# A change to a kernel

A Trainium2 kernel in raw Bass. Each change is traced through the code before it is run; then its result is given, and at the end why.

## The inputs

The reference program's inputs, by name, type and shape:

~~~text
x: float32 [16, 112, 112, 96]
L0_conv_qkv_w: float32 [96, 288]
L0_conv_qkv_b: float32 [288]
L0_conv_proj_w: float32 [96, 96]
L0_conv_proj_b: float32 [96]
L0_conv_rel_bias: float32 [169, 3]
L0_conv_ln1_g: float32 [96]
L0_conv_ln1_b: float32 [96]
L0_conv_ln2_g: float32 [96]
L0_conv_ln2_b: float32 [96]
L0_conv_fc1_w: float32 [96, 384]
L0_conv_fc1_b: float32 [384]
L0_conv_fc2_w: float32 [384, 96]
L0_conv_fc2_b: float32 [96]
L1_conv_dw_kernel: float32 [3, 3, 1, 96]
L1_conv_dw_bias: float32 [96]
L1_conv_pw_kernel: float32 [1, 1, 96, 96]
L1_conv_pw_bias: float32 [96]
L1_conv_gamma: float32 [96]
L1_conv_beta: float32 [96]
L1_conv_moving_mean: float32 [96]
L1_conv_moving_var: float32 [96]
~~~

## The kernel

This version passes the check below. Parts that the changes do not touch are left out, as marked.

~~~python
from contextlib import ExitStack
import numpy as np
import concourse.bass as bass
from concourse import mybir
ALU = mybir.AluOpType
ACT = mybir.ActivationFunctionType
F32 = mybir.dt.float32
AX_X = mybir.AxisListType.X
WS, SHIFT = 7, 3
NT = WS * WS
HW, C, HEADS = 112, 96, 3
HD = C // HEADS
NWIN = HW // WS
TOK = WS * HW
PT_ = WS * NWIN
HALF = TOK // 2
HID = 4 * C
MC = HID // 128
PAIRS = NWIN // 2
GROUPS = [(0, 3), (3, 3), (6, 2)]
HEAD_ORDER = ((0, 1, 2), (2, 0, 1))
HALVES = ((0, 4), (4, 3))
SCALE = float(HD) ** -0.5
LN_EPS, BN_EPS = 1e-4, 1e-3
MASKED = -100.0
MAP_W = HW + 2
AREA = 10
AREAS = 5
TOP_ROWS, LOW_ROWS = 5, 2
ACT_NORM = HALVES[0][1]
LOOP_FIRST = 6
BIAS_LOADS = NT + 1
KEYS = 4 * 16
UNROLL = 4
def swin_conv_kernel(nc, x, qkv_w, qkv_b, proj_w, proj_b, rel_bias_rt, ln1_g, ln1_b, ln2_g, ln2_b,
                     fc1_w, fc1_b, fc2_w, fc2_b, dw_kernel, dw_bias, pw_kernel, pw_bias, gamma, beta,
                     moving_mean, moving_var, eye, rolled_eye, mask, head_blocks, out):
    B = x.shape[0]
    NS = B * NWIN
    LOOPS = (NS - 3 - LOOP_FIRST) // UNROLL
    x_chunks = x.rearrange("b h (c j) f -> (b h c) (j f)", j=WS)
    out_rows = out.rearrange("b h w f -> (b h) w f")
    def nth(strip, tiles, tile):
        if isinstance(strip, int) and strip > NS - 1:
            return tiles * NS
        return tiles * strip + tile + 1
    def wait(eng, sem, count):
        if isinstance(count, int) and count <= 0:
            return
        eng.wait_ge(sem, count)
    def has(strip):
        return not isinstance(strip, int) or 0 <= strip < NS
    def start(value, most):
        if isinstance(value, int):
            return value
        return nc.s_assert_within(value, 0, most,
                                  skip_runtime_bounds_check_because="it follows from the strip's number")
    def steps(eng, step, first=-2):
        for t in range(first, LOOP_FIRST):
            step(t, t % UNROLL)
        with eng.Fori(0, LOOPS) as it:
            for u in range(UNROLL):
                step(it * UNROLL + (LOOP_FIRST + u), (LOOP_FIRST + u) % UNROLL)
        for t in range(LOOP_FIRST + UNROLL * LOOPS, NS + 4):
            step(t, t % UNROLL)
    def is_zero(value, period):
        return 1 - (value + period - 1) // period
    def area_of_strip(s):
        k = s % NWIN
        own = k % 2 + (k + 1) // NWIN + is_zero(s % (2 * NWIN), 2 * NWIN) * 3 \
            + is_zero((s + NWIN) % (2 * NWIN), 2 * NWIN) * 4
        return own * AREA
    def area_below_strip(s):
        k = (s + 1) % NWIN
        below = k % 2 + (k + 1) // NWIN + is_zero((s + 1) % (2 * NWIN), 2 * NWIN) * 4 \
            + is_zero((s + 1 + NWIN) % (2 * NWIN), 2 * NWIN) * 3
        return below * AREA
    with ExitStack() as ctx:
        def sb(name, *shape):
            return ctx.enter_context(nc.sbuf_tensor(name, list(shape), F32))
        def sem(name):
            return ctx.enter_context(nc.semaphore(name))
        ident = sb("ident", 128, 128)
        roll = sb("roll", PT_, PT_)
        heads = sb("heads", 128, 4, C)
        table = sb("table", 128, 2, PAIRS * HEADS, NT)
        wqkv = sb("wqkv", C, 2 * C + 4 * HD)
        wproj = sb("wproj", C + 1, C)
        w1 = sb("w1", C, HID)
        w2 = sb("w2", 128, MC, C)
        wpw = sb("wpw", C + 1, C)
        taps = sb("taps", C, 9)
        cols = sb("cols", C, 8)
        bqkv = sb("bqkv", C, 3)
        bfc1 = sb("bfc1", 128, MC)
        minus_half = sb("minus_half", 128, WS)
        table_load = sb("table_load", 1, 2)
        x_in = sb("x_in", PT_, 4, WS, C)
        xn = sb("xn", PT_, WS, C)
        x1 = sb("x1", PT_, WS, C)
        x1n = sb("x1n", PT_, WS, C)
        o_tile = sb("o_tile", HW, 2, WS, C)
        xT = sb("xT", C, NWIN, 64)
        qT = sb("qT", C, TOK + 16)
        kT = sb("kT", C, TOK)
        kbd = sb("kbd", C, HEADS + 1, TOK)
        prob = sb("prob", 128, PAIRS * HEADS, 64)
        vbd = sb("vbd", 128, 2, NWIN * C)
        probT = sb("probT", 128, 4, 3, 128)
        attnT = sb("attnT", C + 1, NT, NWIN)
        x1T = sb("x1T", C, TOK)
        hT = sb("hT", 128, MC, TOK)
        acc = sb("acc", C + 1, 2, WS, HW)
        ymap = sb("ymap", C, AREAS * AREA, MAP_W)
        smax = sb("smax", 128, PAIRS * HEADS)
        ssum = sb("ssum", 128, PAIRS * HEADS)
        srec = sb("srec", 128, PAIRS * HEADS)
        ln = [{name: sb(f"{name}{i}", PT_, *shape) for name, shape in
               (("stats", (WS, 6)), ("sum", (WS,)), ("diff", (WS,)), ("dev", (WS,)), ("between", (WS,)),
                ("within", (WS,)), ("minus_mean", (WS,)), ("var_eps", (WS,)), ("rstd", (WS,)),
                ("offset", (WS,)))} for i in (1, 2)]
        bank = [ctx.enter_context(nc.psum_tensor(f"bank{i}", [128, 512], F32)) for i in range(8)]
        const_loaded, rows_loaded = sem("const_loaded"), sem("rows_loaded")
        bias_loaded, row_moved = sem("bias_loaded"), sem("row_moved")
        pool_cleared, dve_set, pe_set, pool_set = sem("pool_cleared"), sem("dve_set"), sem("pe_set"), sem("pool_set")
        dve_cleared, row_step = sem("dve_cleared"), sem("row_step")
        x_loaded = [sem(f"x_loaded{i}") for i in range(4)]
        out_stored = [sem(f"out_stored{i}") for i in range(2)]
# ... lines 129 to 147 left out
        xn_rest, x1n_rest = sem("xn_rest"), sem("x1n_rest")
        bias0 = hT[:, 0, 0:HEADS * NT]
        maskt = hT[:, 1, 0:4 * NT].rearrange("p (a b m) -> p a b m", a=2, b=2)
        pw_raw = hT[0:C, 2, 0:C]
# ... lines 152 to 163 left out
        def _(sp):
# ... lines 165 to 172 left out
            ] + [(cols[:, i:i + 1], v.rearrange("(f u) -> f u", u=1))
                 for i, v in enumerate((ln1_g, ln1_b, ln2_g, ln2_b, fc2_b, dw_bias, gamma, moving_var))]
            for dst, src in const:
                sp.dma_start(dst, src).then_inc(const_loaded, 16)
            for dst, src in ((proj_b_row, proj_b), (pw_b_row, pw_bias), (beta_row, beta),
                             (mean_row, moving_mean)):
                sp.dma_start(dst, src.rearrange("(u f) -> u f", u=1)).then_inc(rows_loaded, 16)
            def load(t, phase):
                s = t + 3
                if not has(s):
                    return
                slot = (phase + 3) % UNROLL
                wait(sp, x1_ready, nth(t - 1, 2, 1))
                image, k = s // NWIN, s % NWIN
                first = (image * HW + k * WS + SHIFT) * NWIN
                wrapped = (image * HW + (k + 1) % NWIN * WS) * NWIN
                top = (WS - SHIFT) * NWIN
                dst = x_in[:, slot].rearrange("p j f -> p (j f)")
                sp.dma_start(dst[0:top], x_chunks[bass.ds(start(first, B * HW * NWIN - top), top)]).then_inc(x_loaded[slot], 16)
                sp.dma_start(dst[top:PT_], x_chunks[bass.ds(start(wrapped, B * HW * NWIN - (PT_ - top)), PT_ - top)]).then_inc(x_loaded[slot], 16)
            def spread_keys(t):
                if not has(t + 1):
                    return
                wait(sp, s_psum, nth(t, 3, 2))
                wait(sp, k_copied, nth(t + 1, 2, 1))
                for h, part in ((0, 1), (1, 2), (2, 0), (2, 3)):
                    hp = slice(h * HD, (h + 1) * HD)
                    sp.dma_start(kbd[hp, part, :], kT[hp, :]).then_inc(k_ready, 16)
            def store(t, phase):
                i = t - 4
                if not has(i):
                    return
                slot = phase % 2
                wait(sp, out_ready, nth(i, 2, 1))
                image, k = i // NWIN, (i + 1) % NWIN
                top = image * HW + k * WS + 2
                low = image * HW + (k + 1) % NWIN * WS
                for row, at, n in ((top, 0, TOP_ROWS), (low, TOP_ROWS, LOW_ROWS)):
                    sp.dma_start(out_rows[bass.ds(start(row, B * HW - n), n)].rearrange("r w f -> w r f"),
                                 o_tile[:, slot, at:at + n]).then_inc(out_stored[slot], 16)
            def step(t, phase):
                load(t, phase)
                spread_keys(t)
                store(t, phase)
            load(-3, 1)
            load(-2, 2)
            sp.wait_ge(dve_set, 6)
            sp.dma_start(wproj[C:C + 1], proj_row).then_inc(row_moved, 16)
            sp.wait_ge(dve_set, 11)
            sp.dma_start(wpw[C:C + 1], pw_row).then_inc(row_moved, 16)
            sp.wait_ge(pool_cleared, 1)
            side = 2 * WS - 1
            for jx in range(WS):
                for ry in range(WS):
                    n = jx * WS + ry
                    src = rel_bias_rt[:, WS - 1 - jx:side - jx, WS - 1 - ry:side - ry]
                    sp.dma_start(bias0[n:n + 1], src).then_inc(bias_loaded, 16)
            sp.wait_ge(bias_loaded, 16 * NT)
            sp.dma_start(bias0[64:64 + NT], bias0[0:NT]).then_inc(bias_loaded, 16)
            sp.wait_ge(dve_cleared, 1)
            steps(sp, step, first=-1)
            stores = [(NS + 1) // 2, NS // 2]
            sp.wait_ge(out_stored[1], 32 * stores[0])
            sp.wait_ge(out_stored[0], 32 * stores[1])
        @block.tensor
        def _(pe):
            pe.wait_ge(const_loaded, 16 * 20)
            pe.wait_ge(rows_loaded, 16 * 4)
            for i in range(3):
                pe.matmul(bank[0][0:C, i:i + 1], qkv_raw[:, i * C:(i + 1) * C], cols[:, 1:2], start=True, stop=True)
            for m in range(MC):
                pe.matmul(bank[1][:, m:m + 1], w1_raw[:, m * 128:(m + 1) * 128], cols[:, 3:4], start=True, stop=True)
            pe.matmul(bank[2][0:1, 0:C], cols[:, 5:6], pw_raw, start=True, stop=True).then_inc(pe_set, 1)
            pe.wait_ge(dve_set, 3)
            pe.matmul(bank[3][0:1, 0:C], bqkv[:, 2:3], wproj[0:C], start=True, stop=True).then_inc(pe_set, 1)
            pe.wait_ge(dve_set, 10)
            pe.matmul(bank[4][0:C, 0:C], ones, bn_diag, start=True, stop=True).then_inc(pe_set, 1)
            pe.wait_ge(dve_set, 12)
            pe.wait_ge(row_moved, 32)
            pe.wait_ge(pool_cleared, 2)
            pe.wait_ge(dve_cleared, 1)
            def scores(t):
                if not has(t):
                    return
                wait(pe, q_ready, nth(t, 2, 1))
                wait(pe, k_ready, KEYS * nth(t, 1, 0))
                for g, (first, n) in enumerate(GROUPS):
                    if g == 0:
                        wait(pe, xt_ready, nth(t + 1, 2, 1))
                    elif g == 1:
                        wait(pe, y_ready, nth(t - 2, 2, 1))
                    else:
                        wait(pe, ymap_ready, nth(t - 2, 2, 1))
                    for p in range(n):
                        for side in range(2):
                            w = 2 * (first + p) + side
                            mm = pe.matmul(bank[g][64 * side:64 * side + 64, p * HEADS * NT:(p + 1) * HEADS * NT],
                                           qT[:, w * NT:w * NT + 64],
                                           kbd[:, 1 - (first + p) % 2:4 - (first + p) % 2, w * NT:(w + 1) * NT],
                                           start=True, stop=True)
                    mm.then_inc(s_psum, 1)
            def queries_keys(t):
                if not has(t + 1):
                    return
                wait(pe, xt_ready, nth(t + 1, 2, 1))
                for u in range(2):
                    if u == 0:
                        wait(pe, pt_ready, nth(t - 1, 4, 1))
                    else:
                        wait(pe, ymap_ready, nth(t - 2, 2, 0))
                    pe.matmul(bank[3 + u][0:C, 0:HALF], wqkv[:, 0:C], xT[:, 8 * u:8 * u + 8, 0:NT],
                              start=True, stop=True).then_inc(q_psum, 1)
                for u in range(2):
                    if u == 0:
                        wait(pe, x1_ready, nth(t - 1, 2, 0))
                    else:
                        wait(pe, o_ready, nth(t - 1, 3, 1))
                    pe.matmul(bank[5 + u][0:C, 0:HALF], wqkv[:, C:2 * C], xT[:, 8 * u:8 * u + 8, 0:NT],
                              start=True, stop=True).then_inc(k_psum, 1)
            def values(t, tiles):
                if not has(t + 1):
                    return
                for i in tiles:
                    wait(pe, s_biased, nth(t, 3, i + 1))
                    for j in range(8):
                        for side in range(2):
                            rhs = wqkv[:, 2 * C + side * 2 * HD:2 * C + (side + 1) * 2 * HD]
                            mm = pe.matmul(bank[1 + i][64 * side:64 * side + 64, j * 2 * HD:(j + 1) * 2 * HD],
                                           xT[:, 8 * i + j], rhs, start=True, stop=True)
                    mm.then_inc(v_psum, 1)
            def turn_x1(t):
                if not has(t - 1):
                    return
                for i, (js, b) in enumerate(((range(4, 7), 0), (range(0, 4), 7))):
                    if i == 0:
                        wait(pe, x1n_rest, nth(t - 1, 1, 0))
                        wait(pe, s_biased, nth(t, 3, 0))
                    else:
                        wait(pe, x1n_ready, nth(t - 1, 1, 0))
                        wait(pe, x1_ready, nth(t - 1, 2, 1))
                    for a, j in enumerate(js):
                        mm = pe.transpose(bank[b][0:C, a * PT_:(a + 1) * PT_], x1n[:, j, :], ident[0:PT_, 0:PT_])
                    mm.then_inc(x1t_psum, 1)
            def hidden(t, half):
                if not has(t - 1):
                    return
                for i in range(MC * half, MC * (half + 1)):
                    m = i % MC
                    first, n = ((0, 4), (4, 3))[half]
# ... lines 322 to 329 left out
                    pe.matmul(bank[5 + i % 3][:, 0:n * PT_], w1[:, m * 128:(m + 1) * 128],
                              x1T[:, first * PT_:(first + n) * PT_], start=True, stop=True).then_inc(h_psum, 1)
            def second_layer(t):
                if not has(t - 1):
                    return
                for half, (first, n) in enumerate(((0, 4), (4, 3))):
# ... lines 336 to 341 left out
                    for a in range(n):
                        j = first + a
                        for m in range(MC):
                            mm = pe.matmul(bank[half][0:PT_, a * C:(a + 1) * C], hT[:, m, j * PT_:(j + 1) * PT_],
                                           w2[:, m, :], start=(m == 0), stop=(m == MC - 1))
                    mm.then_inc(y_psum, 1)
            def turn_probs(t, d):
                wait(pe, p_ready, nth(t, 3, (2 * d + 1) // 3))
# ... lines 350 to 357 left out
                for i, slot in enumerate((0, 4, 2)):
                    mm = pe.transpose(b[:, i * 128:(i + 1) * 128], prob[:, 6 * d + slot:6 * d + slot + 2, :], ident[:])
                mm.then_inc(pt_psum, 1)
            def weigh_values(t, phase, d):
                if d == 0:
# ... lines 363 to 370 left out
                for j in range(4):
                    w = 4 * d + j
                    at = (w % 8) * NT
                    side = 64 * (j % 2)
                    for h in range(HEADS):
                        mm = pe.matmul(b[h * HD:(h + 1) * HD, at:at + NT], v[:, w * C + h * HD:w * C + (h + 1) * HD],
                                       probT[:, d, j // 2 if h < 2 else 2, side:side + NT], start=True, stop=True)
                if d > 0:
                    mm.then_inc(o_psum, 1)
            def turn_x(t, i):
                if not has(t + 2):
# ... lines 382 to 389 left out
                for a, j in enumerate(js):
                    mm = pe.transpose(bank[b][0:C, a * PT_:(a + 1) * PT_], xn[:, j, :], perm)
                mm.then_inc(xt_psum, 1)
            def pointwise(t, phase):
                if not has(t - 4):
# ... lines 395 to 397 left out
                for i, ((first, n), b) in enumerate(zip(HALVES, (3, 4))):
# ... lines 399 to 401 left out
                    for a in range(n):
                        mm = pe.matmul(bank[b][0:HW, a * C:(a + 1) * C], acc[:, phase % 2, first + a, :], wpw[:],
                                       start=True, stop=True)
                    mm.then_inc(pw_psum, 1)
            def turn_y(t):
                if not has(t - 1):
                    return
                for i, (first, n, b) in enumerate(((0, 4, 4), (4, 3, 2))):
                    wait(pe, y_ready, nth(t - 1, 2, i))
                    wait(pe, pt_ready, nth(t, 4, i + 2))
                    if i == 0:
                        wait(pe, out_ready, nth(t - 4, 2, 1))
                    for a in range(n):
                        mm = pe.transpose(bank[b][0:C, a * PT_:(a + 1) * PT_], x1[:, first + a, :],
                                          ident[0:PT_, 0:PT_])
                    mm.then_inc(yt_psum, 1)
            def project(t):
                if not has(t):
                    return
                wait(pe, o_ready, nth(t, 3, 2))
                for i, (first, n, b) in enumerate(((0, 4, 5), (4, 3, 7))):
                    if i == 1:
                        wait(pe, xt_ready, nth(t + 2, 2, 0))
                    for a in range(n):
                        j = first + a
                        col = j - SHIFT if j >= SHIFT else j - SHIFT + WS
                        mm = pe.matmul(bank[b][0:PT_, a * C:(a + 1) * C],
                                       attnT[:, col * WS:(col + 1) * WS, :], wproj[:],
                                       start=True, stop=True)
                    mm.then_inc(proj_psum, 1)
            def step(t, phase):
                scores(t)
# ... lines 434 to 438 left out
                hidden(t, 1)
                pointwise(t, phase)
                second_layer(t)
                turn_x(t, 0)
                if has(t):
                    for d in range(3):
                        turn_probs(t, d)
                turn_x(t, 1)
                if has(t):
                    weigh_values(t, phase, 0)
                    turn_probs(t, 3)
                    for d in range(1, 4):
                        weigh_values(t, phase, d)
                turn_y(t)
                project(t)
            steps(pe, step)
        @block.scalar
        def _(act):
            act.wait_ge(dve_set, 12)
            act.wait_ge(pool_cleared, 2)
            act.wait_ge(dve_cleared, 1)
            def exps(t, g):
                if not has(t):
                    return
                first, n = GROUPS[g]
                wait(act, shifted, nth(t, 3, g))
                p = prob[:, HEADS * first:HEADS * (first + n), 0:NT]
                act.activation(p, p, ACT.Exp).then_inc(exp_done, 1)
            def queries(t):
                if not has(t + 1):
                    return
                wait(act, s_psum, nth(t, 3, 2))
                for u in range(2):
                    wait(act, q_psum, nth(t + 1, 2, u))
                    act.activation(qT[:, u * HALF:(u + 1) * HALF], bank[3 + u][0:C, 0:HALF], ACT.Identity,
                                   bias=bqkv[:, 0:1], scale=SCALE).then_inc(q_ready, 1)
            def keys(t):
                if not has(t + 1):
                    return
                wait(act, k_ready, KEYS * nth(t, 1, 0))
                for u in range(2):
                    wait(act, k_psum, nth(t + 1, 2, u))
                    act.activation(kT[:, u * HALF:(u + 1) * HALF], bank[5 + u][0:C, 0:HALF], ACT.Identity,
                                   bias=bqkv[:, 1:2]).then_inc(k_copied, 1)
            def outputs(t, phase):
                if not has(t - 4):
                    return
                slot = phase % 2
                wait(act, out_stored[slot], 32 * ((t - 4) // 2))
                for i, ((first, n), b) in enumerate(zip(HALVES, (3, 4))):
                    wait(act, pw_psum, nth(t - 4, 2, i))
                    act.copy(o_tile[:, slot, first:first + n],
                             bank[b][0:HW, 0:n * C].rearrange("p (r f) -> p r f", r=n)).then_inc(out_ready, 1)
            def normalise(which, s, dst, src, ready):
                b = ln[which]
                wait(act, scale_ready[which], nth(s, 1, 0))
                for j in range(ACT_NORM):
                    last = act.activation(dst[:, j], src[:, j], ACT.Identity, bias=b["offset"][:, j:j + 1],
                                          scale=b["rstd"][:, j:j + 1])
                last.then_inc(ready, 1)
            def x1_turned(t):
                if not has(t - 1):
                    return
                wait(act, h_psum, nth(t - 2, 6, 5))
                for i, (first, n, b) in enumerate(((4, 3, 0), (0, 4, 7))):
                    wait(act, x1t_psum, nth(t - 1, 2, i))
                    act.copy(x1T[:, first * PT_:(first + n) * PT_], bank[b][0:C, 0:n * PT_]).then_inc(x1t_ready, 1)
            def gelus(t):
                if not has(t - 1):
                    return
                act.activation(table_load[:, 1:2], table_load[:, 0:1], ACT.Gelu_apprx_tanh)
                wait(act, y_psum, nth(t - 2, 2, 1))
                for i in range(2 * MC):
                    half, m = i // MC, i % MC
                    first, n = ((0, 4), (4, 3))[half]
                    wait(act, h_psum, nth(t - 1, 6, i))
                    act.activation(hT[:, m, first * PT_:(first + n) * PT_], bank[5 + i % 3][:, 0:n * PT_],
                                   ACT.Gelu_apprx_tanh, bias=bfc1[:, m:m + 1]).then_inc(h_ready, 1)
            def probs_turned(t, tiles):
                if not has(t):
                    return
                wait(act, o_psum, nth(t - 1, 3, 2))
                for d in tiles:
                    wait(act, pt_psum, nth(t, 4, d))
                    act.copy(probT[:, d].rearrange("p i n -> p (i n)"), bank[(2, 3, 4, 2)[d]][:, 0:384])\
                        .then_inc(pt_ready, 1)
            def attention_out(t):
                if not has(t):
                    return
                wait(act, proj_psum, nth(t - 1, 2, 1))
                far = (WS - SHIFT) * WS
                dst = attnT[0:C].rearrange("p n w -> p w n")
                for u, (first, n, b) in enumerate(((0, 8, 5), (8, 4, 6), (12, 4, 7))):
                    wait(act, o_psum, nth(t, 3, u))
                    at = (first % 8) * NT
                    src = bank[b][0:C, at:at + n * NT].rearrange("p (w n) -> p w n", w=n)
                    act.copy(dst[:, first:first + n, 0:far], src[:, :, 0:far])
                    inner = min(n, NWIN - 1 - first)
                    last = act.copy(dst[:, first + 1:first + 1 + inner, far:], src[:, 0:inner, far:])
                    if inner < n:
                        last = act.copy(dst[:, 0, far:], src[:, inner, far:])
                    last.then_inc(o_ready, 1)
            def x_turned(t, i):
                if not has(t + 2):
                    return
                first, n, b = ((0, 4, 7), (4, 3, 0))[i]
                wait(act, v_psum, nth(t + 1, 2, 1))
                wait(act, xt_psum, nth(t + 2, 2, i))
                src = bank[b][0:C, 0:n * PT_].rearrange("p (n w) -> p n w", w=NWIN)
                dst = xT[:].rearrange("p w n -> p n w")[:, first * WS:(first + n) * WS, :]
                act.copy(dst, src).then_inc(xt_ready, 1)
            def into_map(t, phase):
                if not has(t - 1):
                    return
                s = t - 1
                wait(act, top_done, nth(t - 3, 9, 8))
                wait(act, low_done, nth(t - 3, 9, 8))
                area = area_of_strip(s)
                if phase == 0:
                    parts = [(0, 4, area + 2), (4, 3, area + 6 + (s % NWIN + 1) // NWIN)]
                else:
                    parts = [(0, 7, area + 2)]
                parts.append((5, 2, area_below_strip(s)))
                for i, ((first, n), b) in enumerate(zip(HALVES, (4, 2))):
                    wait(act, yt_psum, nth(s, 2, i))
                    src = bank[b][0:C, 0:n * PT_].rearrange("p (j r c) -> p j r c", j=n, r=WS)
                    for r0, nr, row in parts:
                        dst = ymap[:, bass.ds(start(row, AREAS * AREA - nr), nr), 1:1 + HW].rearrange("p r (c j) -> p j r c", j=WS)
                        last = act.activation(dst[:, first:first + n], src[:, :, r0:r0 + nr, :], ACT.Relu,
                                              bias=cols[:, 4:5])
                    last.then_inc(ymap_ready, 1)
            def step(t, phase):
                queries(t)
# ... lines 572 to 575 left out
                x1_turned(t)
                gelus(t)
                for g in range(3):
                    exps(t, g)
                if has(t + 2):
                    wait(act, xt_psum, nth(t + 1, 2, 1))
                    normalise(0, t + 2, xn, x_in[:, (phase + 2) % UNROLL], xn_ready)
                outputs(t, phase)
                probs_turned(t, range(0, 3))
                x_turned(t, 0)
                probs_turned(t, range(3, 4))
                x_turned(t, 1)
                attention_out(t)
                into_map(t, phase)
            steps(act, step)
        @block.vector
        def _(dve):
            dve.memset(attnT[C:C + 1], 1.0)
            dve.memset(acc[C:C + 1], 1.0)
            dve.memset(ones, 1.0).then_inc(dve_set, 1)
            dve.memset(xT[:], 0.0)
            dve.memset(kbd[:], 0.0)
            dve.memset(ymap[:], 0.0).then_inc(dve_cleared, 1)
            dve.wait_ge(const_loaded, 16 * 20)
            dve.wait_ge(rows_loaded, 16 * 4)
            dve.wait_ge(pe_set, 1)
            dve.tensor_tensor(bfc1[:], bank[1][:, 0:MC], bfc1[:], ALU.add).then_inc(dve_set, 1)
            dve.tensor_tensor(bqkv[:], bank[0][0:C, 0:3], bqkv[:], ALU.add).then_inc(dve_set, 1)
            dve.wait_ge(dve_set, 3)
            dve.tensor_scalar(bqkv[:, 0:1], bqkv[:, 0:1], SCALE, None, ALU.mult).then_inc(dve_set, 1)
            dve.tensor_scalar(wqkv[:, 0:2 * C], qkv_raw[:, 0:2 * C], cols[:, 0:1], None, ALU.mult)
            raw_heads = qkv_raw[:, 2 * C:3 * C].rearrange("p (h f) -> p h f", h=HEADS)
            v_heads = wqkv[:, 2 * C:].rearrange("p (h f) -> p h f", h=4)
            dve.tensor_scalar(v_heads[:, 0:2], raw_heads[:, 0:3:2], cols[:, 0:1], None, ALU.mult)
            dve.tensor_scalar(v_heads[:, 2:4], raw_heads[:, 1:3], cols[:, 0:1], None, ALU.mult)\
                .then_inc(dve_set, 1)
            dve.wait_ge(pe_set, 2)
            dve.tensor_tensor(proj_row, bank[3][0:1, 0:C], proj_b_row, ALU.add).then_inc(dve_set, 1)
            dve.tensor_scalar(w1[:], w1_raw, cols[:, 2:3], None, ALU.mult).then_inc(dve_set, 1)
            dve.tensor_scalar(var_eps, cols[:, 7:8], BN_EPS, None, ALU.add).then_inc(dve_set, 1)
            dve.wait_ge(pool_set, 1)
            dve.tensor_tensor(bn_factor, inv_std, cols[:, 6:7], ALU.mult).then_inc(dve_set, 1)
            dve.wait_ge(dve_set, 9)
            dve.tensor_scalar(bn_diag, ident[0:C, 0:C], bn_factor, None, ALU.mult).then_inc(dve_set, 1)
            dve.tensor_tensor(row_a, bank[2][0:1, 0:C], pw_b_row, ALU.add).then_inc(row_step, 1)
            dve.wait_ge(row_step, 1)
            dve.tensor_tensor(row_b, row_a, mean_row, ALU.subtract).then_inc(row_step, 1)
            dve.wait_ge(row_step, 2)
            dve.wait_ge(pe_set, 3)
            dve.tensor_tensor(row_a, row_b, bank[4][0:1, 0:C], ALU.mult).then_inc(row_step, 1)
            dve.wait_ge(row_step, 3)
            dve.tensor_tensor(pw_row, row_a, beta_row, ALU.add).then_inc(dve_set, 1)
            dve.tensor_tensor(wpw[0:C], bank[4][0:C, 0:C], pw_raw, ALU.mult).then_inc(dve_set, 1)
            dve.wait_ge(dve_set, 12)
            dve.wait_ge(dve_cleared, 1)
            dve.wait_ge(pool_cleared, 2)
            dve.wait_ge(row_moved, 32)
            def build_table():
                dve.wait_ge(bias_loaded, 16 * BIAS_LOADS)
                slots = table[:].rearrange("p l (q h) m -> p l q h m", h=HEADS)
                for last_strip in range(2):
                    for pairs, last_pair in ((range(0, PAIRS, 2), 0), (range(1, PAIRS - 2, 2), 0),
                                             (range(PAIRS - 1, PAIRS), 1)):
                        n = len(pairs)
                        m = maskt[:, last_strip, last_pair].unsqueeze(1).broadcast_to([128, n, NT])
                        for i, h in enumerate(HEAD_ORDER[pairs[0] % 2]):
                            b = bias0[:, h * NT:(h + 1) * NT].unsqueeze(1).broadcast_to([128, n, NT])
                            last = dve.tensor_tensor(slots[:, last_strip, pairs[0]:pairs[-1] + 1:2, i], b, m, ALU.add)
                last.then_inc(dve_set, 1)
                dve.wait_ge(dve_set, 13)
            def add_bias(t, phase, g):
                if not has(t):
                    return
                first, n = GROUPS[g]
                if g == 0:
                    wait(dve, pt_psum, nth(t - 1, 4, 3))
                wait(dve, s_psum, nth(t, 3, g))
                which = (t % NWIN + 1) // NWIN if phase == UNROLL - 1 else 0
                bias = (table[:, which] if isinstance(which, int) else table[:, bass.ds(start(which, 1), 1)].squeeze(1))
                dst = prob[:, HEADS * first:HEADS * (first + n), 0:NT]
                dve.tensor_tensor(dst,
                                  bank[g][:, 0:n * HEADS * NT].rearrange("p (a m) -> p a m", m=NT),
                                  bias[:, HEADS * first:HEADS * (first + n)],
                                  ALU.add).then_inc(s_biased, 1)
            def find_max(t, g):
                if not has(t):
                    return
                first, n = GROUPS[g]
                at = slice(HEADS * first, HEADS * (first + n))
                wait(dve, s_biased, nth(t, 3, g))
                dve.tensor_reduce(smax[:, at], prob[:, at, 0:NT], AX_X, ALU.max).then_inc(max_ready, 1)
            def add_up(t, g):
                if not has(t):
                    return
                first, n = GROUPS[g]
                at = slice(HEADS * first, HEADS * (first + n))
                wait(dve, exp_done, nth(t, 3, g))
                p = prob[:, HEADS * first:HEADS * (first + n), 0:NT]
                dve.tensor_reduce(ssum[:, at], p, AX_X, ALU.add).then_inc(sum_done, 1)
                wait(dve, sum_done, nth(t, 3, g))
                dve.reciprocal(srec[:, at], ssum[:, at]).then_inc(rec_ready, 1)
            def tap(t, phase, i):
# ... lines 678 to 681 left out
                top = area_below_strip(c) + 1 + dy
                low = top + TOP_ROWS + ((c + 1) % NWIN + 1) // NWIN
                if i == 0:
                    wait(dve, ymap_ready, nth(c + 1, 2, 1))
                    wait(dve, pw_psum, nth(t - 5, 2, 1))
                for row, at, n, done in ((top, 0, TOP_ROWS, top_done), (low, TOP_ROWS, LOW_ROWS, low_done)):
                    src = ymap[:, bass.ds(start(row, AREAS * AREA - n), n), dx:dx + HW]
                    dst = acc[0:C, (phase + 1) % 2, at:at + n, :]
                    if i == 0:
                        dve.tensor_scalar(dst, src, taps[:, 0:1], None, ALU.mult).then_inc(done, 1)
                    else:
                        wait(dve, done, nth(c, 9, i - 1))
                        dve.scalar_tensor_tensor(out=dst, in0=src, scalar=taps[:, i:i + 1], in1=dst,
                                                 op0=ALU.mult, op1=ALU.add).then_inc(done, 1)
            def values(t, phase, i):
                if not has(t + 1):
                    return
                wait(dve, o_psum, nth(t - 1, 3, 2))
                wait(dve, v_psum, nth(t + 1, 2, i))
                src = bank[1 + i][:].rearrange("p (g w h f) -> p g w h f", g=2, w=4, h=2)
                dst = vbd[:, (phase + 1) % 2, 8 * i * C:8 * (i + 1) * C].rearrange(
                    "p (g w h f) -> p g w h f", g=2, w=4, h=HEADS)
                dve.tensor_tensor(dst[:, :, :, 0:2].rearrange("p g w h f -> p (g w) h f"),
                                  src[:, :, :, 0].rearrange("p g w f -> p (g w) f").unsqueeze(2).broadcast_to([128, 8, 2, HD]),
                                  heads[:, 0, 0:2 * HD].rearrange("p (h f) -> p h f", h=2).unsqueeze(1).broadcast_to([128, 8, 2, HD]),
                                  ALU.mult)
                dve.tensor_tensor(dst[:, :, :, 2], src[:, :, :, 1],
                                  heads[:, :, 2 * HD:].unsqueeze(1).broadcast_to([128, 2, 4, HD]),
                                  ALU.mult).then_inc(v_ready, 1)
            def norm_stats(which, s, src, eps):
                b = ln[which]
                for j in range(WS):
                    last = dve.bn_stats(b["stats"][:, j], src[:, j])
                last.then_inc(stats_done[which], 1)
                st = b["stats"]
                wait(dve, stats_done[which], nth(s, 1, 0))
# ... lines 718 to 729 left out
            def norm_x(t, phase):
                if not has(t + 2):
                    return
                slot = (phase + 2) % UNROLL
                wait(dve, xn_ready, nth(t + 1, 1, 0))
                wait(dve, xn_rest, nth(t + 1, 1, 0))
                wait(dve, x_loaded[slot], 32 * ((t + 2) // UNROLL + 1))
                norm_stats(0, t + 2, x_in[:, slot], LN_EPS)
            def add_x1(t):
                if not has(t - 1):
                    return
                wait(dve, x1n_ready, nth(t - 1, 1, 0))
                wait(dve, x1n_rest, nth(t - 1, 1, 0))
                wait(dve, x1_ready, nth(t - 1, 2, 1))
                for i, (first, n) in enumerate(((0, 4), (4, 3))):
                    wait(dve, y_psum, nth(t - 1, 2, i))
                    js = slice(first, first + n)
                    dve.tensor_tensor(x1[:, js], bank[i][0:PT_, 0:n * C].rearrange("p (j f) -> p j f", j=n),
                                      x1[:, js], ALU.add).then_inc(y_ready, 1)
            def add_x(t, phase):
                if not has(t):
                    return
                wait(dve, yt_psum, nth(t - 1, 2, 1))
                for i, (first, n, b) in enumerate(((0, 4, 5), (4, 3, 7))):
                    wait(dve, proj_psum, nth(t, 2, i))
                    js = slice(first, first + n)
                    dve.tensor_tensor(x1[:, js], bank[b][0:PT_, 0:n * C].rearrange("p (j f) -> p j f", j=n),
                                      x_in[:, phase, js], ALU.add).then_inc(x1_ready, 1)
                wait(dve, x1_ready, nth(t, 2, 1))
                norm_stats(1, t, x1, LN_EPS)
# ... lines 760 to 766 left out
                values(t, phase, 0)
                tap(t, phase, 2)
                values(t, phase, 1)
                norm_x(t, phase)
                if isinstance(t, int) and t == -1:
                    build_table()
                tap(t, phase, 3)
                tap(t, phase, 4)
                for g in range(3):
                    add_up(t, g)
                add_x1(t)
                for i in range(5, 9):
                    tap(t, phase, i)
                add_x(t, phase)
            steps(dve, step)
        @block.gpsimd
        def _(pool):
            pool.memset(bias0, 0.0).then_inc(pool_cleared, 1)
            pool.memset(minus_half[:], -0.5)
            pool.memset(table_load[:], 0.0)
            pool.memset(qT[:, TOK:], 0.0)
            pool.memset(prob[:], 0.0).then_inc(pool_cleared, 1)
            pool.wait_ge(pool_cleared, 2)
            pool.wait_ge(dve_set, 8)
            pool.tensor_tensor(inv_std, var_eps, minus_half[0:C, 0:1], ALU.pow).then_inc(pool_set, 1)
            def shift(t, g):
                if not has(t):
                    return
                first, n = GROUPS[g]
                wait(pool, max_ready, nth(t, 3, g))
                p = prob[:, HEADS * first:HEADS * (first + n), 0:NT]
                m = smax[:, HEADS * first:HEADS * (first + n)].unsqueeze(2).broadcast_to([128, HEADS * n, NT])
                pool.tensor_tensor(p, p, m, ALU.subtract).then_inc(shifted, 1)
            def divide(t, g):
                if not has(t):
                    return
                first, n = GROUPS[g]
                wait(pool, rec_ready, nth(t, 3, g))
                p = prob[:, HEADS * first:HEADS * (first + n), 0:NT]
                r = srec[:, HEADS * first:HEADS * (first + n)].unsqueeze(2).broadcast_to([128, HEADS * n, NT])
                pool.tensor_tensor(p, p, r, ALU.mult).then_inc(p_ready, 1)
            def root(which, s, dst, src, done):
                b = ln[which]
                wait(pool, ln_ready[which], nth(s, 1, 0))
                pool.tensor_tensor(b["rstd"][:], b["var_eps"][:], minus_half[0:PT_], ALU.pow)\
                    .then_inc(rstd_done[which], 1)
                wait(pool, rstd_done[which], nth(s, 1, 0))
                pool.tensor_tensor(b["offset"][:], b["minus_mean"][:], b["rstd"][:], ALU.mult)\
                    .then_inc(scale_ready[which], 1)
                for j in range(ACT_NORM, WS):
                    last = pool.tensor_scalar(dst[:, j], src[:, j], b["minus_mean"][:, j:j + 1],
                                              b["rstd"][:, j:j + 1], ALU.add, ALU.mult)
                last.then_inc(done, 1)
            def step(t, phase):
                if has(t - 1):
                    wait(pool, x1t_psum, nth(t - 2, 2, 1))
                    root(1, t - 1, x1n, x1, x1n_rest)
                shift(t, 0)
                shift(t, 1)
                shift(t, 2)
                if has(t + 2):
                    wait(pool, xt_psum, nth(t + 1, 2, 1))
                    root(0, t + 2, xn, x_in[:, (phase + 2) % UNROLL], xn_rest)
                for g in range(3):
                    divide(t, g)
            steps(pool, step)
_F = "float32"
_BLOCK = "L0_conv_"
_CONV = "L1_conv_"
_INS = ([_BLOCK + n for n in ("qkv_w", "qkv_b", "proj_w", "proj_b", "rel_bias", "ln1_g", "ln1_b", "ln2_g", "ln2_b",
                              "fc1_w", "fc1_b", "fc2_w", "fc2_b")]
        + [_CONV + n for n in ("dw_kernel", "dw_bias", "pw_kernel", "pw_bias", "gamma", "beta", "moving_mean",
                               "moving_var")])
def constants():
    eye = np.eye(128, dtype=_F)
    rolled = np.zeros((PT_, PT_), _F)
    for r in range(WS):
        for w in range(NWIN):
            rolled[r * NWIN + (w + 1) % NWIN, r * NWIN + w] = 1.0
    col, row = np.arange(NT) // WS, np.arange(NT) % WS
    far_col, far_row = col >= WS - SHIFT, row >= WS - SHIFT
    apart_col = far_col[:, None] != far_col[None, :]
    apart_row = far_row[:, None] != far_row[None, :]
    mask = np.zeros((128, 2, 2, NT), _F)
    for last_strip in range(2):
        for last_pair in range(2):
            for side in range(2):
                apart = (apart_row if last_strip else np.zeros_like(apart_row)) | (
                    apart_col if last_pair and side else np.zeros_like(apart_col))
                mask[64 * side:64 * side + NT, last_strip, last_pair] = np.where(apart, MASKED, 0.0)
    blocks = np.zeros((128, 4, C), _F)
    blocks[0:64, :, 0:HD] = 1.0
    blocks[64:128, :, HD:2 * HD] = 1.0
    blocks[0:64, 0:2, 2 * HD:] = 1.0
    blocks[64:128, 2:4, 2 * HD:] = 1.0
    return {"eye": eye, "rolled_eye": rolled, "mask": mask, "head_blocks": blocks}
def kernel(**inputs):
    import concourse.bacc as bacc
    from concourse.bass_utils import run_bass_kernel_spmd
    nc = bacc.Bacc("TRN2", target_bir_lowering=False, num_devices=1)
    arrays, args = {}, []
    def give(name, a):
        a = np.ascontiguousarray(a)
        arrays[name] = a
        args.append(nc.dram_tensor(name, a.shape, mybir.dt.from_np(a.dtype), kind="ExternalInput").ap())
    give("in_x", inputs["x"])
    for name in _INS:
        a = np.asarray(inputs[name])
        if name.endswith("rel_bias"):
            side = 2 * WS - 1
            a = a.reshape(side, side, HEADS)[::-1, ::-1].transpose(2, 1, 0)
        elif name.endswith("qkv_b"):
            a = a.reshape(3, C).T
        elif name.endswith("fc1_b"):
            a = a.reshape(MC, 128).T
        elif name.endswith("dw_kernel"):
            a = a.reshape(9, C).T
        give("in_" + name, a)
    for name, a in constants().items():
        give("const_" + name, a)
    shape = tuple(inputs["x"].shape)
    args.append(nc.dram_tensor("out_0", shape, F32, kind="ExternalOutput").ap())
    swin_conv_kernel(nc, *args)
    r = run_bass_kernel_spmd(nc, [arrays], core_ids=[0])
    return r.results[0]["out_0"]
~~~

## The check

Each version is built for the chip and then run in the instruction-level simulator with its race detector on. The run must end, and the outputs must be finite and agree with the reference within bounds. A version can fail by a data race, a semaphore race, a deadlock, NaN or inf, wrong values, a read of memory that it has not written, or a refusal by the build. The simulator fills memory that was never written with NaN and refuses most reads of bytes that still belong to an earlier tile.

## Change 1, to the kernel above

~~~diff
--- before.py
+++ after.py
@@ -100,8 +100,8 @@
         x1 = sb("x1", PT_, WS, C)
         x1n = sb("x1n", PT_, WS, C)
         o_tile = sb("o_tile", HW, 2, WS, C)
-        xT = sb("xT", C, NWIN, 64)
-        qT = sb("qT", C, TOK + 16)
+        xT = sb("xT", C, TOK)
+        qT = sb("qT", C, TOK)
         kT = sb("kT", C, TOK)
         kbd = sb("kbd", C, HEADS + 1, TOK)
         prob = sb("prob", 128, PAIRS * HEADS, 64)
@@ -229,13 +229,14 @@
                     sp.dma_start(bias0[n:n + 1], src).then_inc(bias_loaded, 16)
             sp.wait_ge(bias_loaded, 16 * NT)
             sp.dma_start(bias0[64:64 + NT], bias0[0:NT]).then_inc(bias_loaded, 16)
-            sp.wait_ge(dve_cleared, 1)
+            sp.wait_ge(dve_cleared, 2)
             steps(sp, step, first=-1)
             stores = [(NS + 1) // 2, NS // 2]
             sp.wait_ge(out_stored[1], 32 * stores[0])
             sp.wait_ge(out_stored[0], 32 * stores[1])
         @block.tensor
         def _(pe):
+            pe.wait_ge(dve_cleared, 1)
             pe.wait_ge(const_loaded, 16 * 20)
             pe.wait_ge(rows_loaded, 16 * 4)
             for i in range(3):
@@ -250,7 +251,7 @@
             pe.wait_ge(dve_set, 12)
             pe.wait_ge(row_moved, 32)
             pe.wait_ge(pool_cleared, 2)
-            pe.wait_ge(dve_cleared, 1)
+            pe.wait_ge(dve_cleared, 2)
             def scores(t):
                 if not has(t):
                     return
@@ -266,8 +267,8 @@
                     for p in range(n):
                         for side in range(2):
                             w = 2 * (first + p) + side
-                            mm = pe.matmul(bank[g][64 * side:64 * side + 64, p * HEADS * NT:(p + 1) * HEADS * NT],
-                                           qT[:, w * NT:w * NT + 64],
+                            mm = pe.matmul(bank[g][64 * side:64 * side + NT, p * HEADS * NT:(p + 1) * HEADS * NT],
+                                           qT[:, w * NT:(w + 1) * NT],
                                            kbd[:, 1 - (first + p) % 2:4 - (first + p) % 2, w * NT:(w + 1) * NT],
                                            start=True, stop=True)
                     mm.then_inc(s_psum, 1)
@@ -280,14 +281,14 @@
                         wait(pe, pt_ready, nth(t - 1, 4, 1))
                     else:
                         wait(pe, ymap_ready, nth(t - 2, 2, 0))
-                    pe.matmul(bank[3 + u][0:C, 0:HALF], wqkv[:, 0:C], xT[:, 8 * u:8 * u + 8, 0:NT],
+                    pe.matmul(bank[3 + u][0:C, 0:HALF], wqkv[:, 0:C], xT[:, u * HALF:(u + 1) * HALF],
                               start=True, stop=True).then_inc(q_psum, 1)
                 for u in range(2):
                     if u == 0:
                         wait(pe, x1_ready, nth(t - 1, 2, 0))
                     else:
                         wait(pe, o_ready, nth(t - 1, 3, 1))
-                    pe.matmul(bank[5 + u][0:C, 0:HALF], wqkv[:, C:2 * C], xT[:, 8 * u:8 * u + 8, 0:NT],
+                    pe.matmul(bank[5 + u][0:C, 0:HALF], wqkv[:, C:2 * C], xT[:, u * HALF:(u + 1) * HALF],
                               start=True, stop=True).then_inc(k_psum, 1)
             def values(t, tiles):
                 if not has(t + 1):
@@ -297,8 +298,8 @@
                     for j in range(8):
                         for side in range(2):
                             rhs = wqkv[:, 2 * C + side * 2 * HD:2 * C + (side + 1) * 2 * HD]
-                            mm = pe.matmul(bank[1 + i][64 * side:64 * side + 64, j * 2 * HD:(j + 1) * 2 * HD],
-                                           xT[:, 8 * i + j], rhs, start=True, stop=True)
+                            mm = pe.matmul(bank[1 + i][64 * side:64 * side + NT, j * 2 * HD:(j + 1) * 2 * HD],
+                                           xT[:, (8 * i + j) * NT:(8 * i + j + 1) * NT], rhs, start=True, stop=True)
                     mm.then_inc(v_psum, 1)
             def turn_x1(t):
                 if not has(t - 1):
@@ -456,7 +457,7 @@
         def _(act):
             act.wait_ge(dve_set, 12)
             act.wait_ge(pool_cleared, 2)
-            act.wait_ge(dve_cleared, 1)
+            act.wait_ge(dve_cleared, 2)
             def exps(t, g):
                 if not has(t):
                     return
@@ -545,7 +546,7 @@
                 wait(act, v_psum, nth(t + 1, 2, 1))
                 wait(act, xt_psum, nth(t + 2, 2, i))
                 src = bank[b][0:C, 0:n * PT_].rearrange("p (n w) -> p n w", w=NWIN)
-                dst = xT[:].rearrange("p w n -> p n w")[:, first * WS:(first + n) * WS, :]
+                dst = xT[:].rearrange("p (w n) -> p n w", w=NWIN)[:, first * WS:(first + n) * WS, :]
                 act.copy(dst, src).then_inc(xt_ready, 1)
             def into_map(t, phase):
                 if not has(t - 1):
@@ -593,7 +594,9 @@
             dve.memset(attnT[C:C + 1], 1.0)
             dve.memset(acc[C:C + 1], 1.0)
             dve.memset(ones, 1.0).then_inc(dve_set, 1)
-            dve.memset(xT[:], 0.0)
+            for b in range(3):
+                last = dve.memset(bank[b][:], 0.0)
+            last.then_inc(dve_cleared, 1)
             dve.memset(kbd[:], 0.0)
             dve.memset(ymap[:], 0.0).then_inc(dve_cleared, 1)
             dve.wait_ge(const_loaded, 16 * 20)
@@ -627,7 +630,7 @@
             dve.tensor_tensor(pw_row, row_a, beta_row, ALU.add).then_inc(dve_set, 1)
             dve.tensor_tensor(wpw[0:C], bank[4][0:C, 0:C], pw_raw, ALU.mult).then_inc(dve_set, 1)
             dve.wait_ge(dve_set, 12)
-            dve.wait_ge(dve_cleared, 1)
+            dve.wait_ge(dve_cleared, 2)
             dve.wait_ge(pool_cleared, 2)
             dve.wait_ge(row_moved, 32)
             def build_table():
@@ -784,7 +787,6 @@
             pool.memset(bias0, 0.0).then_inc(pool_cleared, 1)
             pool.memset(minus_half[:], -0.5)
             pool.memset(table_load[:], 0.0)
-            pool.memset(qT[:, TOK:], 0.0)
             pool.memset(prob[:], 0.0).then_inc(pool_cleared, 1)
             pool.wait_ge(pool_cleared, 2)
             pool.wait_ge(dve_set, 8)
@@ -855,10 +857,11 @@
                     apart_col if last_pair and side else np.zeros_like(apart_col))
                 mask[64 * side:64 * side + NT, last_strip, last_pair] = np.where(apart, MASKED, 0.0)
     blocks = np.zeros((128, 4, C), _F)
-    blocks[0:64, :, 0:HD] = 1.0
-    blocks[64:128, :, HD:2 * HD] = 1.0
-    blocks[0:64, 0:2, 2 * HD:] = 1.0
-    blocks[64:128, 2:4, 2 * HD:] = 1.0
+    first, second = slice(0, NT), slice(64, 64 + NT)
+    blocks[first, :, 0:HD] = 1.0
+    blocks[second, :, HD:2 * HD] = 1.0
+    blocks[first, 0:2, 2 * HD:] = 1.0
+    blocks[second, 2:4, 2 * HD:] = 1.0
     return {"eye": eye, "rolled_eye": rolled, "mask": mask, "head_blocks": blocks}
 def kernel(**inputs):
     import concourse.bacc as bacc
~~~

### Trace

1. Hunks in order.
- `xT` becomes [C, 784] (was 16×64) and `qT` becomes [C, 784] (was 800).
- SP's wait on `dve_cleared` rises to 2.
- PE gains `wait_ge(dve_cleared, 1)` before its setup matmuls, and its later wait rises to 2.
- Scores write 49 rows at 0 and 64 of banks 0-2, not 64 rows, with `qT` slices of 49.
- Queries and keys read flat halves of `xT`.
- PE `values` writes 49 rows at 0 and 64 of banks 1 and 2.
- ACT's wait rises to 2, and `x_turned` addresses `xT` as `(w n)`.
- DVE clears banks 0-2 with a new increment instead of clearing `xT`, and its own wait rises to 2.
- Pool loses the `qT[:, TOK:]` memset.
- `head_blocks` is zero at rows 49-63 and 113-127.

2. Shapes. TOK = 7·112 = 784 = 16·49, and HALF = 392 = 8·49. For u=0 the query operand is columns 0-391, windows 0-7; for u=1 it is 392-783, windows 8-15. The output is [96, 392] = 1568 bytes, inside a bank. For scores, w=0 reads 0:49, w=7 reads 343:392 and w=15 reads 735:784, so the last slice ends exactly at the tensor's end. In `values`, i=1, j=7 gives (15·49):(16·49) = 735:784. Nothing runs past a row.

3. Does `x_turned` still fill every column of `xT`? With `"p (w n) -> p n w"`, n is 49 long with step 1 and w is 16 long with step 49. First=0, n=4 gives tokens 0-27; first=4, n=3 gives tokens 28-48; each covers all 16 windows. The source is [96, 28, 16] or [96, 21, 16], with the same dimensions as the destination. All 784 columns are written before `xt_ready` reaches 2, which `queries_keys` awaits through `nth(t + 1, 2, 1)`. The lost memset served only columns 49-63, which no longer exist. The same holds for `qT`: ACT `queries` writes 0:392 and 392:784.

4. Operand legality. The stationary operand is 96×49, and the output starts at partition 0 or 64 and ends at 48 or 112. The Trainium skill's tensor engine page takes the column tile from the output's start partition at 0/32/64/96; 49 columns from 64 stay inside the array. A VectorE memset of [128, 512] fp32 in PSUM is a four-byte write of one bank, which is permitted.

5. Semaphore `dve_cleared`. The three bank memsets precede increment 1; `kbd` and `ymap` memsets precede increment 2. Both come from DVE, a strict FIFO, so value 1 has one source and cannot stand for the second increment. SP, PE, ACT and DVE all use 2 before their steps, covering `kbd` and `ymap`. Pool never waited on it, and its `pool_cleared` still goes 1 then 2, because the removed memset carried no increment.

6. Deadlock at setup? DVE reaches increment 1 after memsets only, with no wait in front. PE then passes, does its matmuls and raises `pe_set`, which DVE awaits later. Increment 2 also precedes every DVE wait. There is no cycle.

7. Setup conflicts. PE writes `bank[0][0:C, i]`, `bank[1][:, m]` and `bank[2][0:1, 0:C]` after `dve_cleared` >= 1, so no PE write meets the memset in a bank. DVE's first read of bank 0 or 1 comes after `pe_set` 1. ACT touches none of these banks before its wait for 2.

8. Main question: who wrote the pad rows that DVE still reads? `add_bias` reads `bank[g][:, 0:n*HEADS*NT]`, all 128 rows, while scores write rows 0-48 and 64-112. Rows 49-63 and 113-127 hold older data. Bank 0: the memset, then x and x1 transposes on rows 0-95 and the second layer's rows 0-111. Bank 1: the memset, `bfc1` sums in three columns on all rows, and the second layer. Bank 2: the memset, x1 transposes and probability transposes. All are finite in a correct run. Full-bank memsets cover all 512 columns, so at t=-1 the `src = bank[1 + i][:]` read meets no unwritten word.

9. Does `start=True` disturb those rows? The PSUM page says that it clears bits over the bank and touched quadrants but leaves data alone, and that bytes not written remain readable by VectorE. Every printed matmul in banks 0-2 either starts with `start=True` or, in the second layer, starts with m=0 on the same output. Bits set on the inactive rows of a quadrant therefore cannot make a later group accumulate.

10. Are reads of stale rows ordered after their writers? The writers are PE instructions before the matmul that raises `s_psum` or `v_psum`, and matmuls complete in program order. The memset is on DVE, before its `wait_ge(dve_cleared, 2)`. For the next overwriter, the DVE reads spanned all 128 rows before too, so the releasing counts such as `s_biased` cover the same footprint. Parts of `hidden`, `second_layer`, `turn_probs`, `weigh_values` and `turn_x` are left out and unchanged; nothing is inferred from them.

11. Where does stale data go in softmax? Bias rows 49-63 and 113-127 are zero from `pool.memset(bias0, 0.0)` and the copies write only 0:49 and 64:113; the mask is zero there. A pad row is finite; subtracting its maximum gives exponentials at most 1 and a sum at least 1, so the reciprocal is finite. After the transpose pad queries are columns 49-63 and 113-127 of `probT`. `weigh_values` takes `side:side + NT`, i.e. 0:49 or 64:113, so they are dropped.

12. Pad keys. Columns 49-63 of `prob` stay zero from Pool's memset, since all softmax work uses `0:NT`. On the other operand, `vbd` rows 49-63 and 113-127 are stale finite values times `heads`, now zero: the new `first`/`second` slices leave those rows at 0. Both `tensor_tensor` calls in DVE `values` multiply by `heads`, for heads 0-1 and head 2. The contraction over 128 rows adds exactly 0. Row 112 is token 48 of side 1, and `slice(64, 113)` includes it.

13. Middle trip, t=8: `values` on PE waits `s_biased` for tile i+1 before overwriting bank 1+i, as before; rows 49-63 then carry the scores' era leftovers, which the zero mask removes. At the last strip, `has(t + 1)` suppresses values and scores run on the same geometry. No growth arises, since nothing computed from pad rows feeds back into a used result.

14. Weighing. No ordering, count, shape or arithmetic fault was found. The riskiest new access is the whole-bank DVE read of rows that the new 49-row matmuls skip; `last = dve.memset(bank[b][:], 0.0)` with PE's wait for 1 closes the unwritten case, and the narrowed `blocks[first...]` closes the value case. A small doubt remains about how reads of rows outside the newest group are treated. The forecast is a pass.

Verdict before the run: it passes the check (chance of passing: 88 in 100).

### Result

The version passed the check.

## Why change 1 passed

A near version failed with a data race:

~~~text
PsumBankConflict: PSUM bank conflict (core 0): PE WRITE(bank0) and the earlier DVE WRITE(bank0) both use PSUM bank 0, partitions 0-31, and nothing orders them: the earlier instruction is DVE instruction #4 and engine PE is only synchronized with DVE instructions through #0.
Prior Instruction I-6531 : DVE Memset out=[dt.float32@bank0_set:[[512, 128], [1, 512]]] mode=Const constant=0 
Current Instruction I-637 :  PE Matmult wait:S[rows_loaded]>=64 out=[dt.float32@bank0_set:[[512, 96], [1, 1]]] in=[dt.float32@cols_set+1:[[8, 96], [1, 1]], dt.float32@hT_set+1664:[[2352, 96], [1, 96]]] start_tensor_calc=True stop_tensor_calc=True tile_size=(128, 128) tile_position=(0, 0) 
~~~

From that version to this one (the hunks that bear on the fault; one other is left out):

~~~diff
--- before.py
+++ after.py
@@ -230,5 +230,5 @@
             sp.wait_ge(bias_loaded, 16 * NT)
             sp.dma_start(bias0[64:64 + NT], bias0[0:NT]).then_inc(bias_loaded, 16)
-            sp.wait_ge(dve_cleared, 1)
+            sp.wait_ge(dve_cleared, 2)
             steps(sp, step, first=-1)
             stores = [(NS + 1) // 2, NS // 2]
@@ -237,4 +237,5 @@
         @block.tensor
         def _(pe):
+            pe.wait_ge(dve_cleared, 1)
             pe.wait_ge(const_loaded, 16 * 20)
             pe.wait_ge(rows_loaded, 16 * 4)
@@ -251,5 +252,5 @@
             pe.wait_ge(row_moved, 32)
             pe.wait_ge(pool_cleared, 2)
-            pe.wait_ge(dve_cleared, 1)
+            pe.wait_ge(dve_cleared, 2)
             def scores(t):
                 if not has(t):
@@ -457,5 +458,5 @@
             act.wait_ge(dve_set, 12)
             act.wait_ge(pool_cleared, 2)
-            act.wait_ge(dve_cleared, 1)
+            act.wait_ge(dve_cleared, 2)
             def exps(t, g):
                 if not has(t):
@@ -595,5 +596,6 @@
             dve.memset(ones, 1.0).then_inc(dve_set, 1)
             for b in range(3):
-                dve.memset(bank[b][:], 0.0)
+                last = dve.memset(bank[b][:], 0.0)
+            last.then_inc(dve_cleared, 1)
             dve.memset(kbd[:], 0.0)
             dve.memset(ymap[:], 0.0).then_inc(dve_cleared, 1)
@@ -629,5 +631,5 @@
             dve.tensor_tensor(wpw[0:C], bank[4][0:C, 0:C], pw_raw, ALU.mult).then_inc(dve_set, 1)
             dve.wait_ge(dve_set, 12)
-            dve.wait_ge(dve_cleared, 1)
+            dve.wait_ge(dve_cleared, 2)
             dve.wait_ge(pool_cleared, 2)
             dve.wait_ge(row_moved, 32)
~~~

The easiest place to break was the start. DVE now clears banks 0 to 2, while PE writes its setup results into the same banks. `pe.wait_ge(dve_cleared, 1)` stands before the first of them. The increment it needs comes from `last.then_inc(dve_cleared, 1)`, on the last of three memsets in DVE's strict FIFO queue.

The near version had neither line. PE then waited only for loads, and the message names the pair: DVE's Memset of bank 0 and PE's Matmult whose input is `cols_set+1`. This is the `qkv_raw` product with `cols[:, 1:2]`; the message prints its wait for `rows_loaded` at 64, and the code before it waits only for `const_loaded` besides. PE was synchronized with DVE only through #0, and the Memset is #4. The rule comes from the message and the PSUM page of the Trainium skill: two engines on one bank and quadrant must be ordered.

Because the semaphore now counts two events, the waits before the main steps rise to 2, so they still cover `kbd` and `ymap`. The passing kernel before the change had no DVE memset of a bank; DVE first read banks 0 and 1 after `pe_set`.

The memset cannot simply be dropped: at t = -1 `src = bank[1 + i][:]` reads rows 49-63 and 113-127, which the 49-row matmuls skip (that variant not run).

The trace in hindsight. Step 7 decided it: each setup write on PE comes after `dve_cleared` reaches 1. Steps 5 and 6 support it, since both increments come from DVE in order and both precede every DVE wait. Step 8 shows why the clearing is needed.

Step 8's list for bank 0 is incomplete: the setup sums into `bank[0][0:C, i:i + 1]` also write rows 49-63, in three columns, and they too are finite.

Recounted: 16 · 49 = 784, 392 · 4 = 1568 bytes, `values` fills 8 · 64 = 512 columns, and row 112 is 64 + 48. Step 14 rests the value case on the narrowed `blocks`; step 12's zero columns 49-63 of `prob` also make those products 0 for finite data.

Step 10 names left-out parts and infers nothing from them. The pass settles, for the simulator, step 14's doubt about reading rows outside the newest group; it settles nothing about the chip.

To carry over. When a change adds a memset of PSUM banks on one engine, find the first instruction of every other engine that touches those banks, setup matmuls included, and check that it is ordered after the memset, for example by a wait for the memset's increment or for that of a later compute instruction in the same engine's queue. If the increment joins a semaphore already in use, recount every wait on it.
